# A change to a kernel

A Trainium2 kernel in raw Bass. Each change is traced through the code before it is run; then its result is given, and at the end why.

## The inputs

From the reference program:

~~~python
kernel_name = 'mk_perceiver_d1_seqx_r4_abe5f5'
~~~

The reference program's inputs, by name, type and shape:

~~~text
x: float32 [1, 128, 256]
ctx_1024: float32 [1, 12544, 256]
L0_xattn_W_q: float32 [256, 256]
L0_xattn_b_q: float32 [256]
L0_xattn_W_k: float32 [256, 256]
L0_xattn_b_k: float32 [256]
L0_xattn_W_v: float32 [256, 256]
L0_xattn_b_v: float32 [256]
L0_xattn_W_o: float32 [256, 256]
L0_xattn_b_o: float32 [256]
L0_attn_w_q: float32 [1024, 256]
L0_attn_w_kv: float32 [128, 256]
L0_attn_w_out: float32 [256, 1024]
L0_attn_ln_g: float32 [256]
L0_attn_ln_b: float32 [256]
L0_attn_lno_g: float32 [256]
L0_attn_lno_b: float32 [256]
L0_ffn_Wqkv: float32 [6, 256, 3072]
L0_ffn_q_scale: float32 [6, 64]
L0_ffn_k_scale: float32 [6, 64]
L0_ffn_Wo: float32 [6, 1024, 256]
L0_ffn_ln_g: float32 [6, 256]
L0_ffn_ln_b: float32 [6, 256]
L0_ffn_W1: float32 [6, 256, 1364]
L0_ffn_b1: float32 [6, 1364]
L0_ffn_W2: float32 [6, 682, 256]
L0_ffn_b2: float32 [6, 256]
~~~

## The kernel

This version passes the check below. Parts that the changes do not touch are left out, as marked.

~~~python
from contextlib import ExitStack
import concourse.bass as bass
import numpy as np
from concourse import mybir
F32 = mybir.dt.float32
BF16 = mybir.dt.bfloat16
I32 = mybir.dt.int32
ALU = mybir.AluOpType
ACT = mybir.ActivationFunctionType
AX_X = mybir.AxisListType.X
P = 128
D = 256
DB = D // P
S = 12544
XH, XD = 16, 16
HT = P // XD
XS = float(XD) ** -0.5
C1 = 448
# ... lines 19 to 24 stand in the diff
HP = H // 2
FF = 682
FB = -(-FF // P)
FR = FF - (FB - 1) * P
DEPTH = 6
WINDOW = 64
MQA_SCALE = float(HD) ** -1.0
QK_SCALE = 8.0
EPS = 1e-5
# ... lines 34 to 52 stand in the diff
    half = np.arange(0, HD, 2, dtype=np.float32)
    freqs = i.astype(np.float32)[:, None] * (1.0 / 10000.0 ** (half / HD)).astype(np.float32)[None, :]
    base = (half + 0.4 * HD) / (1.4 * HD)
    power = (i - P // 2) / (WINDOW // 2)
    scale = (base[None, :].astype(np.float32) ** power[:, None].astype(np.float32)).astype(np.float32)
    cos, sin = np.cos(freqs), np.sin(freqs)
    for c0, s0, sc in ((COSQ, SINQ, scale), (COSK, SINK, 1.0 / scale)):
        t[:, c0:c0 + HD] = np.concatenate([cos * sc, cos * sc], 1)
        t[:, s0:s0 + HD] = np.concatenate([-sin * sc, sin * sc], 1)
    return t
def build(nc, x, ctxT, wqT, wkT, wvT, woT, aq, akv, ao, wqkv, wo, w1, w2, cols, rows, consts, out):
    with ExitStack() as ctx:
        def sb(name, shape, dt=F32):
            return ctx.enter_context(nc.sbuf_tensor(name, shape, dt))
        known = {}
        def sem(name):
            if name not in known:
                known[name] = ctx.enter_context(nc.semaphore(name))
            return known[name]
        ps = ctx.enter_context(nc.psum_tensor("ps", [P, 8, 512], F32))
# ... lines 73 to 75 left out
        keysT = arena[:].rearrange("p (t n) -> p t n", t=DB)
        place = [0]
        def view(n, c=None):
            v = arena[:, place[0]:place[0] + n]
            place[0] += n
            return v if c is None else v.rearrange("p (g c) -> p g c", c=c)
        wqkv_s = view(DB * 3 * INNER, 3 * INNER)
        wo_s = view(HP * D, D)
        w1_s = view(DB * 2 * FF, 2 * FF)
        w2_s = view(FB * D, D)
# ... lines 86 to 108 stand in the diff
        rowv = sb("rowv", [P, ROWS])
        con = sb("con", [P, CONSTS])
        ones = sb("ones", [P, P])
        zeros = sb("zeros", [P, P])
        xt = sb("xt", [P, D])
        zt = sb("zt", [P, D])
        xn = sb("xn", [P, D])
        xn2 = sb("xn2", [P, D])
# ... lines 117 to 125 left out
        stats = sb("stats", [P, 2, 6])
        mv = sb("mv", [P, 2])
        rstd = sb("rstd", [P, 1])
        smax = sb("smax", [P, H])
        ssum = sb("ssum", [P, H])
        sinv = sb("sinv", [P, H])
        nrm = sb("nrm", [P, 2, H])
        rnrm = sb("rnrm", [P, 2, H])
        newt = sb("newt", [P, 2, H])
        rtab = sb("rtab", [P, 4, HD])
# ... lines 136 to 144 stand in the diff
        wq_s, wk_s, wv_s, wxo_s = (wx[:, n] for n in range(4))
        ident = con[:, IDENT:IDENT + P]
        shiftm = con[:, SHIFT:SHIFT + P]
        def blocks(w):
            return w.rearrange("(b p) n -> p b n", p=P)
        ctx_v = blocks(ctxT)
        def bc(v, g, c):
# ... lines 152 to 157 stand in the diff
            def load(dst, src, name):
                sp.dma_start(dst, src).then_inc(sem(name), 16)
            load(xt[:], x, "x_in")
            load(con[:], consts, "con_in")
            load(colv[:], cols, "col_in")
            load(wq_s, blocks(wqT), "wq_in")
            load(wk_s, blocks(wkT), "wk_in")
            for c in range(2):
                load(ctx1[:, c], ctx_v[:, :, c * C1:(c + 1) * C1], f"ctx1_in{c}")
# ... lines 167 to 189 stand in the diff
            w2_loads(w2[0])
            with sp.Fori(1, DEPTH) as i:
                sp.wait_ge(sem("v_projected"), i * 2)
                load(wqkv_s, blocks(wqkv[bass.ds(i, 1)].rearrange("a c n -> (a c) n")), "wqkv_in")
                sp.wait_ge(sem("attn_projected"), i + 1)
                load(wo_s, blocks(wo[bass.ds(i, 1)].rearrange("a c n -> (a c) n")), "wo_in")
                sp.wait_ge(sem("lin_projected"), i)
                load(w1_s, blocks(w1[bass.ds(i, 1)].rearrange("a c n -> (a c) n")), "w1_in")
                sp.wait_ge(sem("ffn_projected"), i)
                w2_loads(w2[bass.ds(i, 1)].rearrange("a c n -> (a c) n"))
            sp.wait_ge(sem("result"), 1)
            load(out, xn[:], "stored")
# ... lines 202 to 207 stand in the diff
            nc.gpsimd.memset(kT2[:], 0.0).then_inc(sem("mqa_keys_zero"), 1)
            nc.gpsimd.memset(warm[:, 0:1], 0.0).then_inc(sem("gelu_warm"), 1)
            nc.gpsimd.memset(warm[:, 1:2], 0.0).then_inc(sem("exp_warm"), 1)
            pool.wait_ge(sem("con_in"), 16)
            nc.gpsimd.tensor_copy(ident16[:], ident)
            for m, c0 in enumerate((CAUSAL, BAND)):
# ... lines 214 to 229 stand in the diff
            pool.wait_ge(sem("col_in"), 16)
            def layer_vectors(i):
                G = nc.gpsimd
                G.tensor_copy(fcol[:, 0:2 * DB].rearrange("p (b g) -> p g b", g=2),
                              colv[:, FG:B1A].rearrange("p (g l b) -> p g l b", g=2, b=DB)[:, :, bass.ds(i, 1), :]
                              .rearrange("p g l b -> p g (l b)"))
                G.tensor_copy(fcol[:, 2 * DB:].rearrange("p (g f) -> p g f", g=2),
                              colv[:, B1A:COLS].rearrange("p (g l f) -> p g l f", g=2, f=FB)[:, :, bass.ds(i, 1), :]
                              .rearrange("p g l f -> p g (l f)"))
                half = HD // 2
# ... lines 240 to 251 left out
        def _(pe):
            mm = nc.tensor.matmul
            def project(dst, lhsT, rhs):
                for n, (a, b) in enumerate(zip(lhsT, rhs)):
                    last = mm(dst, a, b, start=n == 0, stop=n == len(lhsT) - 1)
                return last
# ... lines 258 to 262 left out
            pe.wait_ge(sem("xq_normed"), 1)
            transpose_blocks(banks(7, 1, P), xn).then_inc(sem("xq_turned"), 1)
            pe.wait_ge(sem("wq_in"), 16)
            pe.wait_ge(sem("xqT_ready"), 1)
            for t in range(DB):
                last = project(ps[:, 6, t * P:(t + 1) * P], [wq_s[:, b, t * P:(t + 1) * P] for b in range(DB)],
                               [xT[:, b, :] for b in range(DB)])
            last.then_inc(sem("queries_projected"), 1)
            def project_keys(c, b, arrived, free=None):
                pe.wait_ge(sem(f"ctx1_in{b}"), arrived)
                if free is not None:
                    pe.wait_ge(sem("keys_kept"), free)
                for t in range(DB):
# ... lines 276 to 296 stand in the diff
                project_keys(i * 2 + 1, 1, i * 16 + 16, i * 2 + 1)
                rough_scores(i * 2, 0)
                project_keys(i * 2 + 2, 0, i * 16 + 32, i * 2 + 2)
                rough_scores(i * 2 + 1, 1)
            project_keys(N1 - 1, 1, 8 * N1, N1 - 1)
            rough_scores(N1 - 2, 0)
            rough_scores(N1 - 1, 1)
            pe.wait_ge(sem("ones_set"), 1)
            pe.wait_ge(sem("maxima_spread"), 1)
            for n in range(4):
# ... lines 307 to 327 stand in the diff
                for t in range(DB):
                    pe.wait_ge(sem("exps_ready"), c * 2 + (t + 1))
                    for h in range(t * HT, (t + 1) * HT):
                        g, j = divmod(h, 4)
                        last = mm(ps[32 * j:32 * j + VW, 4, g * P:(g + 1) * P], vaug[:, b, h, :],
                                  expd[:, b, h * P:(h + 1) * P], start=False,
                                  stop=last_step, skip_group_check=True)
# ... lines 335 to 352 stand in the diff
            pe.wait_ge(sem("xout_normed"), 1)
            transpose_blocks(banks(1, 1, P), onat).then_inc(sem("xnat_turned"), 1)
            pe.wait_ge(sem("xnatT_ready"), 1)
            pe.wait_ge(sem("wxo_in"), 16)
            project(ps[:, 2, 0:D], [xT[:, b, :] for b in range(DB)],
# ... lines 358 to 386 left out
            pe.wait_ge(sem("xa_normed"), 1)
            transpose_blocks(banks(7, 1, P), xn2).then_inc(sem("xa_turned"), 1)
            pe.wait_ge(sem("xaT_ready"), 1)
            pe.wait_ge(sem("aq_in"), 16)
# ... lines 391 to 404 left out
            with pe.Fori(0, DEPTH) as i:
                pe.wait_ge(sem("z_ready"), i * 2 + 1)
# ... lines 407 to 416 left out
                for name, n, b0 in (("k", 1, 0), ("q", 0, 2)):
                    pe.wait_ge(sem(f"{name}_rotated"), i + 1)
                    for k in range(HP):
                        src = rot[:, n * H + 2 * k:n * H + 2 * k + 2, :].rearrange("p a b -> p (a b)")
# ... lines 421 to 429 left out
                pe.wait_ge(sem("z_ready"), i * 2 + 2)
                mm(ps[:, 7, 0:P], shiftm, zt[:, P:2 * P], start=True, stop=True).then_inc(sem("z_shifted"), 1)
                pe.wait_ge(sem("f_normed"), i + 1)
                transpose_blocks(banks(0, 1, P), xn2).then_inc(sem("f_turned"), 1)
# ... lines 434 to 443 left out
                rowsof = [P] * (FB - 1) + [FR]
                project(ps[:, 5, 0:D], [uT[0:m, f, :] for f, m in enumerate(rowsof)],
                        [w2_s[0:m, f, :] for f, m in enumerate(rowsof)]).then_inc(sem("ffn_projected"), 1)
        @block.scalar
        def _(act):
            def copy(dst, src):
# ... lines 450 to 484 stand in the diff
            copy(xT[:], banks(1, 1, P)[:, 0:DB, :]).then_inc(sem("xnatT_ready"), 1)
            def attention(n4, n):
                for h in range(H):
                    if h % 4 == 0:
                        act.wait_ge(sem("bias_ready"), n4 + (h // 4 + 1))
                    last = nc.scalar.activation(probs[:, h, :], banks(4, 4, P)[:, h, :], ACT.Exp,
                                                scale=expscale[:, h:h + 1], bias=expbias[:, h:h + 1],
# ... lines 492 to 494 left out
            def turned(n4, n):
                for b in (0, 2):
                    act.wait_ge(sem("probs_turned"), n4 + (b + 1))
                    copy(probsT[:, 4 * b:4 * b + 4, :], banks(b, 1, P)).then_inc(sem("probsT_even"), 1)
                act.wait_ge(sem("weighed"), n * 2 - 1)
                copy(outT[:, 0:4, :], banks(4, 1, P)).then_inc(sem("outT_lo"), 1)
            act.wait_ge(sem("xa_turned"), 1)
            for b in range(DB):
                last = nc.scalar.activation(xT[:, b, :], ps[:, 7, b * P:(b + 1) * P], ACT.Identity,
                                            scale=colv[:, LNG + b:LNG + b + 1], bias=colv[:, LNB + b:LNB + b + 1])
            last.then_inc(sem("xaT_ready"), 1)
            act.wait_ge(sem("mqa_q_projected"), 1)
            copy(qT_s, banks(0, 2, P)).then_inc(sem("mqa_q_ready"), 1)
            attention(0, 1)
            turned(0, 1)
            with act.Fori(0, DEPTH) as i:
                act.wait_ge(sem("z_turned"), i + 1)
                copy(xT[:], banks(0, 1, P)[:, 0:DB, :]).then_inc(sem("zT_ready"), 1)
                for name, n in (("k", 1), ("q", 0), ("v", 2)):
                    for k in range(2):
                        act.wait_ge(sem(f"{name}_projected"), i * 2 + (k + 1))
                        h0 = n * H + k * HP
                        copy(qkv_s[:, h0:h0 + HP, :], banks(2 + 2 * n + k, 1, HD)).then_inc(sem(f"{name}_half_kept"), 1)
# ... lines 518 to 523 left out
                copy(kT_s[0:HD, :, 0:P], banks(0, 2, P)[0:HD]).then_inc(sem("kT_lo"), 1)
                act.wait_ge(sem("q_turned"), i + 1)
                copy(qT_s, banks(2, 2, P)).then_inc(sem("qT_ready"), 1)
                attention(i * 4 + 4, i + 2)
                act.wait_ge(sem("gelu_warm"), i + 1)
                nc.scalar.activation(warm[:, 0:1], con[:, IDENT:IDENT + 1], ACT.Gelu).then_inc(sem("gelu_warm"), 1)
                turned(i * 4 + 4, i + 2)
                act.wait_ge(sem("f_turned"), i + 1)
                for b in range(DB):
                    last = nc.scalar.activation(xT[:, b, :], ps[:, 0, b * P:(b + 1) * P], ACT.Identity,
                                                scale=fcol[:, 2 * b:2 * b + 1], bias=fcol[:, 2 * b + 1:2 * b + 2])
                last.then_inc(sem("fT_ready"), 1)
                act.wait_ge(sem("gate_projected"), i + 1)
                for f in range(FB):
                    m = P if f < FB - 1 else FR
                    nc.scalar.activation(gel[0:m, f, :], banks(3, 2, P)[0:m, f, :], ACT.Gelu,
                                         bias=fcol[0:m, 2 * DB + FB + f:2 * DB + FB + f + 1])\
                        .then_inc(sem("gelu_ready"), 1)
                act.wait_ge(sem("exp_warm"), i + 1)
                nc.scalar.activation(warm[:, 1:2], con[:, IDENT:IDENT + 1], ACT.Exp).then_inc(sem("exp_warm"), 1)
        @block.vector
        def _(dve):
            V = nc.vector
            def link(ins, name, n=1):
# ... lines 548 to 588 stand in the diff
            dve.wait_ge(sem("vaug_set"), 1)
            dve.wait_ge(sem("shift_ready"), 1)
            def step(b, n, weighed=None):
                if weighed is not None:
                    dve.wait_ge(sem("step_weighed"), weighed)
                for t in range(DB):
                    dve.wait_ge(sem("scores_ready"), n + (t + 1))
                    cut = slice(t * HT * P, (t + 1) * HT * P)
                    V.tensor_tensor(expd[:, b, cut], ps[:, 2 * t:2 * t + 2, :].rearrange("p a b -> p (a b)"),
                                    shift[:, cut], ALU.subtract).then_inc(sem("scores_shifted"), 1)
                V.tensor_copy(vaug[:, b, :, 0:XD], ps[:, 5 + b, 0:D].rearrange("p (h d) -> p h d", d=XD))\
                    .then_inc(sem("values_kept"), 1)
            step(0, 0)
            step(1, 2)
            with dve.Fori(1, N2 // 2) as i:
                for b in range(2):
                    step(b, i * 4 + 2 * b, i * 2 + (b - 1))
            dve.wait_ge(sem("xout_turned"), 1)
# ... lines 607 to 615 stand in the diff
            def attention(n4, n, negscale):
                for b in range(4):
                    dve.wait_ge(sem("sim_ready"), n4 + (b + 1))
                    hs = slice(4 * b, 4 * b + 4)
                    link(V.reduce_max(smax[:, hs], banks(4 + b, 1, P), AX_X), "sim_max", n4 + (b + 1))
                    V.tensor_tensor(expbias[:, hs], smax[:, hs], negscale[:, hs], ALU.mult)\
                        .then_inc(sem("bias_ready"), 1)
                for b in range(4):
                    hs = slice(4 * b, 4 * b + 4)
                    dve.wait_ge(sem("sim_exp"), n4 + (b + 1))
                    link(V.reciprocal(sinv[:, hs], ssum[:, hs]), "sim_inverted", n4 + (b + 1))
                    V.tensor_tensor(probs[:, hs, :], probs[:, hs, :], bc(sinv[:, hs], 4, P), ALU.mult)\
                        .then_inc(sem("probs_ready"), 1)
                for b in (1, 3):
                    dve.wait_ge(sem("probs_turned"), n4 + (b + 1))
# ... lines 631 to 638 stand in the diff
            V.tensor_copy(kT2[HD:P, P:2 * P], ps[HD:P, 2, 0:P])
# ... lines 640 to 650 stand in the diff
                    src = qkv_s[:, n * H:(n + 1) * H, :]
                    dst = rot[:, n * H:(n + 1) * H, :]
                    half = HD // 2
                    for k in range(2):
                        dve.wait_ge(sem(f"{name}_half_kept"), i * 2 + (k + 1))
                        hs = slice(k * HP, (k + 1) * HP)
                        V.tensor_tensor(dst[:, hs, :], src[:, hs, :], bg(rtab[:, 2 * n, :], HP, HD), ALU.mult)
                    V.tensor_tensor(swapped[:, :, 0:half], src[:, :, half:HD],
# ... lines 659 to 673 stand in the diff
                link(V.tensor_scalar(negscale[:], rnrm[:, 0, :], -QK_SCALE, None, ALU.mult), "scales_ready", i + 1)
                dve.wait_ge(sem("k_turned"), i + 1)
                V.tensor_copy(kT_s[HD:P, :, P:2 * P], banks(0, 2, P)[HD:P]).then_inc(sem("kT_hi"), 1)
                attention(i * 4 + 4, i + 2, negscale)
                dve.wait_ge(sem("attn_projected"), i + 2)
                V.tensor_tensor(zt[:], zt[:], ps[:, 6, 0:D], ALU.add).then_inc(sem("z_ready"), 1)
# ... lines 680 to 690 stand in the diff
                dve.wait_ge(sem("lin_projected"), i + 1)
                for f in range(FB):
                    m = P if f < FB - 1 else FR
                    dve.wait_ge(sem("gelu_ready"), i * FB + (f + 1))
                    last = V.scalar_tensor_tensor(out=uT[0:m, f, :], in0=banks(1, 2, P)[0:m, f, :],
                                                  scalar=fcol[0:m, 2 * DB + f:2 * DB + f + 1], in1=gel[0:m, f, :],
                                                  op0=ALU.add, op1=ALU.mult)
# ... lines 698 to 700 left out
                V.tensor_tensor(zt[:], zb[:], ps[:, 5, 0:D], ALU.add).then_inc(sem("z_ready"), 1)
            dve.wait_ge(sem("z_ready"), 2 * DEPTH + 1)
            V.tensor_tensor(xn[:], xt[:], zt[:], ALU.add).then_inc(sem("result"), 1)
_OUT = (P, D)
def kernel(**inputs):
# ... lines 706 to 710 left out
    def turn(w):
        return _np.ascontiguousarray(w.T)
    def cols(v, n):
        v = v.reshape(-1, v.shape[-1])
        full = _np.zeros((v.shape[0], n * P), v.dtype)
        full[:, :v.shape[1]] = v
# ... lines 717 to 723 stand in the diff
        "L0_xattn_b_v", "L0_xattn_b_o", "L0_attn_lno_g", "L0_attn_lno_b", "L0_ffn_b2",
        "L0_ffn_q_scale", "L0_ffn_k_scale")])
# ... lines 726 to 732 stand in the diff
        "w1_dram": _np.ascontiguousarray(a["L0_ffn_W1"]), "w2_dram": _np.ascontiguousarray(a["L0_ffn_W2"]),
        "cols_dram": colv, "rows_dram": rowv, "consts_dram": constants(),
# ... lines 735 to 742 left out
~~~

## The check

Each version is built for the chip and then run in the instruction-level simulator with its race detector on. The run must end, and the outputs must be finite and agree with the reference within bounds. A version can fail by a data race, a semaphore race, a deadlock, NaN or inf, wrong values, a read of memory that it has not written, or a refusal by the build. The simulator fills memory that was never written with NaN and refuses most reads of bytes that still belong to an earlier tile.

## Change 1, to the kernel above

~~~diff
--- before.py
+++ after.py
@@ -19,6 +19,12 @@
 N1 = S // C1
 C2 = 128
 N2 = S // C2
+UNIT = 2 * C2
+NU = S // UNIT
+GR = 32
+NG = D // GR
+COPIED = (0, 2, 3, 5, 7)
+DIRECT = (1, 4, 6)
 VW = XD + 1
 H, HD = 16, 64
 INNER = H * HD
@@ -34,19 +40,23 @@
 MASKED = -1e30
 NORM_FLOOR = 1e-12
 NEWTON = 3
+ROOT_STEPS = 1 + 3 * NEWTON
 ROOT_GUESS = float(0x5F3759DF)
-IDENT, SHIFT, HEADM, CAUSAL, BAND, COSQ, SINQ, COSK, SINK, CONSTS = np.cumsum(
-    [0, P, P, HT, P, P, HD, HD, HD, HD]).tolist()
+IDENT, SHIFT, HEADM, GROUPM, CAUSAL, BAND, COSQ, SINQ, COSK, SINK, CONSTS = np.cumsum(
+    [0, P, P, HT, 2, P, P, HD, HD, HD, HD]).tolist()
 BQ, BK, LNG, LNB, FG, FBIAS, B1A, B1G, COLS = np.cumsum(
     [0, DB, DB, DB, DB, DB * DEPTH, DB * DEPTH, FB * DEPTH, FB * DEPTH]).tolist()
 BV, BO, LOG, LOB, B2, QSC, KSC, ROWS = np.cumsum(
     [0, D, D, D, D, D * DEPTH, HD * DEPTH, HD * DEPTH]).tolist()
+ROW_FEATURE = np.arange(D).reshape(DB, P // GR, GR).transpose(0, 2, 1).reshape(D)
 def constants():
     t = np.zeros((P, CONSTS), np.float32)
     i = np.arange(P)
     t[:, IDENT:IDENT + P] = np.eye(P)
     t[:, SHIFT:SHIFT + P] = np.eye(P, k=1)
-    t[:, HEADM:HEADM + HT] = i[:, None] // XD == np.arange(HT)[None, :]
+    feature = ROW_FEATURE[:P]
+    t[:, HEADM:HEADM + HT] = feature[:, None] // XD == np.arange(HT)[None, :]
+    t[:, GROUPM:GROUPM + 2] = feature[:, None] % GR // XD == np.arange(2)[None, :]
     q, k = i[:, None], i[None, :]
     t[:, CAUSAL:CAUSAL + P] = np.where(k > q, MASKED, 0.0)
     t[:, BAND:BAND + P] = np.where((k > q) | (q > k + WINDOW), MASKED, 0.0)
@@ -86,23 +96,24 @@
         qkv_s = view(3 * INNER, HD)
         rot = view(2 * INNER, HD)
         squares = view(2 * INNER, HD)
+        aq_s = squares.rearrange("p g c -> p (g c)").rearrange("p (b n) -> p b n", b=DB)
         swapped = view(INNER, HD)
         qT_s = view(HP * P, P)
         kT_s = view(HP * 2 * P, 2 * P)
         assert place[0] <= DB * S
-        qbd = sb("qbd", [P, DB, HT, P])
         qbd16 = sb("qbd16", [P, DB, HT, P], BF16)
         keys16 = sb("keys16", [P, 2, DB, C1], BF16)
         ctx1 = sb("ctx1", [P, 2, DB, C1])
-        ctx2 = sb("ctx2", [P, 2, DB, C2])
-        keyst = sb("keyst", [P, 2, DB, C2])
+        ctx2 = sb("ctx2", [P, 2, DB, UNIT])
+        qstack = sb("qstack", [P, 2, NG, 2 * P], BF16)
+        kstack = sb("kstack", [P, 2, NG, UNIT], BF16)
+        queries = sb("queries", [P, DB, P])
         shift = sb("shift", [P, XH * P])
         expd = sb("expd", [P, 2, XH * P])
         vaug = sb("vaug", [P, 2, XH, VW])
         maxpart = sb("maxpart", [P, N1, XH])
         xmax = sb("xmax", [P, XH])
         wx = sb("wx", [P, 4, DB, D])
-        aq_s = sb("aq_s", [P, DB, INNER])
         akv_s = sb("akv_s", [P, DB, 2 * HD])
         ao_s = sb("ao_s", [P, HP, D])
         colv = sb("colv", [P, COLS])
@@ -136,9 +147,19 @@
         zb = sb("zb", [P, D])
         oT_s = ctx1[:].rearrange("p a b n -> p (a b n)")[:, 0:512]
         fcol = sb("fcol", [P, 2 * DB + 2 * FB])
-        onat = sb("onat", [P, D])
+        onat = queries[:].rearrange("p b q -> p (b q)")
         probs = shift[:].rearrange("p (h q) -> p h q", q=P)
-        uT = qbd[:, 0, 0:FB, :]
+        uT = ctx1[:].rearrange("p a b n -> p (a b n)")[:, 512:512 + FB * P].rearrange("p (f q) -> p f q", q=P)
+        kparts = ctx1[:].rearrange("p a b n -> p (a b n)").bitcast(BF16)[:, 0:2 * 3 * DB * UNIT].rearrange(
+            "p (u s b n) -> p u s b n", u=2, s=3, b=DB)
+        krest = keys16[:].rearrange("p a b n -> p (a b n)").bitcast(F32)[:, 0:DB * UNIT].rearrange(
+            "p (b n) -> p b n", b=DB)
+        flatstack = kstack[:].rearrange("p u g n -> p (u g n)")
+        qparts = flatstack[:, 0:3 * DB * P].rearrange("p (s b q) -> p s b q", s=3, b=DB)
+        qdiag = flatstack[:, 3 * DB * P:3 * DB * P + 3 * DB * 2 * P].rearrange("p (s b n) -> p s b n", s=3, b=DB)
+        rough = expd[:].rearrange("p a n -> p (a n)").bitcast(BF16)
+        runmax = rough[:, 0:2 * len(COPIED) * C1].rearrange("p (a n) -> p a n", a=len(COPIED))
+        copied = rough[:, 2 * len(COPIED) * C1:(2 * len(COPIED) + 4) * C1].rearrange("p (a n) -> p a n", a=2)
         probsT = expd[:, 0, :].rearrange("p (h q) -> p h q", q=P)
         outT = expd[:, 1, 0:HP * P].rearrange("p (h q) -> p h q", q=P)
         gel = expd[:, 1, HP * P:HP * P + FB * P].rearrange("p (f q) -> p f q", q=P)
@@ -152,6 +173,12 @@
             return v.unsqueeze(2).to_broadcast([P, g, c])
         def bg(v, g, c):
             return v.unsqueeze(1).to_broadcast([P, g, c])
+        def wait(eng, name, n):
+            if not isinstance(n, int) or n > 0:
+                eng.wait_ge(sem(name), n)
+        def stacked(block, half_of, dst):
+            rows_r = dst[GR * block:GR * (block + 1)]
+            return [(rows_r[:, t * NG // DB:(t + 1) * NG // DB, :], half_of[:, t, :]) for t in range(DB)]
         block = ctx.enter_context(nc.Block())
         @block.sync
         def _(sp):
@@ -167,23 +194,42 @@
             load(wv_s, blocks(wvT), "wv_in")
             load(rowv[:], rows.partition_broadcast(P), "row_in")
             load(wxo_s, blocks(woT), "wxo_in")
-            load(aq_s[:], blocks(aq), "aq_in")
             load(akv_s[:], blocks(akv), "akv_in")
+            sp.wait_ge(sem("queries_split"), 1)
+            sp.wait_ge(sem("qstack_zero"), 1)
+            for half, parts in enumerate(((0, 0, 0, 1), (2, 1, 1))):
+                for blk, s in enumerate(parts):
+                    for dst, src in (stacked(blk, qdiag[:, s], qstack[:, half])):
+                        load(dst, src, "queries_stacked")
             load(ao_s[:], blocks(ao), "ao_in")
-            for c in range(2):
-                load(ctx2[:, c], ctx_v[:, :, c * C2:(c + 1) * C2], f"ctx2_in{c}")
+            def load_values(u, b):
+                wait(sp, "values_projected", u * 2 - 2)
+                load(ctx2[:, b], ctx_v[:, :, bass.ds(u * UNIT, UNIT)], f"ctx2_in{b}")
+            load_values(0, 0)
+            load_values(1, 1)
             with sp.Fori(1, N1 // 2) as i:
                 for b in range(2):
                     sp.wait_ge(sem("keys_projected"), i * 2 + (b - 1))
                     load(ctx1[:, b], ctx_v[:, :, bass.ds(i * (2 * C1) + b * C1, C1)], f"ctx1_in{b}")
-            with sp.Fori(1, N2 // 2) as i:
+            def stack_keys(u, b):
+                sp.wait_ge(sem("part3_ready"), u + 1)
+                wait(sp, "scores_ready", u * 4 - 4)
+                for blk, s in enumerate((0, 1, 2, 0)):
+                    for dst, src in (stacked(blk, kparts[:, b, s], kstack[:, b])):
+                        load(dst, src, f"stacked{b}")
+            stack_keys(0, 0)
+            stack_keys(1, 1)
+            with sp.Fori(1, NU // 2) as i:
                 for b in range(2):
-                    sp.wait_ge(sem("values_projected"), i * 2 + (b - 1))
-                    load(ctx2[:, b], ctx_v[:, :, bass.ds(i * (2 * C2) + b * C2, C2)], f"ctx2_in{b}")
+                    load_values(i * 2 + b, b)
+                    stack_keys(i * 2 + b, b)
+            load_values(NU - 1, 0)
+            stack_keys(NU - 1, 0)
             def w2_loads(w2_i):
                 load(w2_s[:, 0:FB - 1, :], w2_i[0:(FB - 1) * P, :].rearrange("(b p) n -> p b n", p=P), "w2_in")
                 load(w2_s[0:FR, FB - 1, :], w2_i[(FB - 1) * P:FF, :], "w2_in")
-            sp.wait_ge(sem("keys_staged"), N2)
+            sp.wait_ge(sem("rest_ready"), NU)
+            load(aq_s, blocks(aq), "aq_in")
             load(wqkv_s, blocks(wqkv[0]), "wqkv_in")
             load(wo_s, blocks(wo[0]), "wo_in")
             load(w1_s, blocks(w1[0]), "w1_in")
@@ -202,6 +248,8 @@
             sp.wait_ge(sem("stored"), 16)
         @block.gpsimd
         def _(pool):
+            nc.gpsimd.memset(runmax, -3e38).then_inc(sem("runmax_set"), 1)
+            nc.gpsimd.memset(qstack[:, 1, :, :], 0.0).then_inc(sem("qstack_zero"), 1)
             nc.gpsimd.memset(ones[:], 1.0).then_inc(sem("ones_set"), 1)
             nc.gpsimd.memset(zeros[:], 0.0).then_inc(sem("zeros_set"), 1)
             nc.gpsimd.memset(vaug[:], 1.0).then_inc(sem("vaug_set"), 1)
@@ -214,16 +262,20 @@
                 for k in range(4):
                     last = nc.gpsimd.tensor_copy(masks16[:, m, k, :], con[:, c0:c0 + P])
             last.then_inc(sem("masks_ready"), 1)
-            def stage_keys(c, b, free=None):
-                if free is not None:
-                    pool.wait_ge(sem("scores_ready"), free)
-                nc.gpsimd.tensor_copy(keyst[:, b], keysT[:, :, bass.ds(c, C2)]).then_inc(sem("keys_staged"), 1)
-            pool.wait_ge(sem("keys_kept"), N1)
-            stage_keys(0, 0)
-            stage_keys(C2, 1)
-            with pool.Fori(1, N2 // 2) as i:
+            def split_keys(u, b):
+                pool.wait_ge(sem("part1_ready"), u + 1)
+                wait(pool, "part3_ready", u)
+                nc.gpsimd.tensor_tensor(krest, keysT[:, :, bass.ds(u * UNIT, UNIT)], kparts[:, b, 0], ALU.subtract)\
+                    .then_inc(sem("rest_ready"), 1)
+                pool.wait_ge(sem("part2_ready"), u + 1)
+                nc.gpsimd.tensor_tensor(kparts[:, b, 2], krest, kparts[:, b, 1], ALU.subtract)\
+                    .then_inc(sem("part3_ready"), 1)
+            split_keys(0, 0)
+            split_keys(1, 1)
+            with pool.Fori(1, NU // 2) as i:
                 for b in range(2):
-                    stage_keys(i * (2 * C2) + b * C2, b, i * 4 + (2 * b - 2))
+                    split_keys(i * 2 + b, b)
+            split_keys(NU - 1, 0)
             pool.wait_ge(sem("scores_ready"), 2 * N2)
             nc.gpsimd.memset(kT_s[:], 0.0).then_inc(sem("keys_zero"), 1)
             pool.wait_ge(sem("row_in"), 16)
@@ -276,21 +328,27 @@
                     last = project(ps[:, t, 0:C1], [wk_s[:, k, t * P:(t + 1) * P] for k in range(DB)],
                                    [ctx1[:, b, k, :] for k in range(DB)])
                 last.then_inc(sem("keys_projected"), 1)
-            def rough_scores(c, b, first=False):
-                pe.wait_ge(sem("keys_kept"), c + 1)
+            def rough_scores(c, b):
+                pe.wait_ge(sem("keys_rounded"), c + 1)
                 for hp in range(XH // 2):
-                    if not (first and hp < 2):
-                        pe.wait_ge(sem("maxima_taken"), c * 8 + (hp - 1))
+                    if hp in COPIED:
+                        a = COPIED.index(hp)
+                        b0 = 4 + 2 * ((b * len(COPIED) + a) % 2)
+                        wait(pe, "rough_copied", c * len(COPIED) + (a - 1))
+                        done = "rough_for_copy"
+                    else:
+                        b0 = 2
+                        wait(pe, "maxima_taken", c * len(DIRECT) + DIRECT.index(hp))
+                        done = "rough_for_max"
                     for k in range(2):
                         t, j = divmod(2 * hp + k, HT)
-                        last = mm(ps[:, 2 + 2 * (hp % 2) + k, 0:C1], qbd16[:, t, j, :], keys16[:, b, t, :],
-                                  start=True, stop=True)
-                    last.then_inc(sem("rough_ready"), 1)
+                        last = mm(ps[:, b0 + k, 0:C1], qbd16[:, t, j, :], keys16[:, b, t, :], start=True, stop=True)
+                    last.then_inc(sem(done), 1)
             pe.wait_ge(sem("wk_in"), 16)
             project_keys(0, 0, 16)
-            pe.wait_ge(sem("queries_rounded"), 1)
+            pe.wait_ge(sem("queries_ready"), 1)
             project_keys(1, 1, 16, 1)
-            rough_scores(0, 0, True)
+            rough_scores(0, 0)
             project_keys(2, 0, 32, 2)
             rough_scores(1, 1)
             with pe.Fori(1, N1 // 2 - 1) as i:
@@ -307,21 +365,22 @@
                 last = mm(ps[:, n, :], ones[:], expd[:, 1, n * 512:(n + 1) * 512], start=True, stop=True)
             last.then_inc(sem("shift_summed"), 1)
             pe.wait_ge(sem("zeros_set"), 1)
-            mm(ps[:, 4, :], zeros[:], qbd[:, 0, 0:4, :].rearrange("p a b -> p (a b)"), start=True, stop=False,
+            mm(ps[:, 4, :], zeros[:], shift[:, 0:512], start=True, stop=False,
                skip_group_check=True)
-            def scores(b, arrived, staged, taken=None, moved=None):
-                pe.wait_ge(sem(f"ctx2_in{b}"), arrived)
-                if moved is not None:
-                    pe.wait_ge(sem("values_kept"), moved)
-                project(ps[:, 5 + b, 0:D], [ctx2[:, b, k, :] for k in range(DB)],
+            def scores(c, j, arrived):
+                b, ub = j % 2, j // 2
+                pe.wait_ge(sem(f"ctx2_in{ub}"), arrived * 16)
+                wait(pe, "values_kept", c - 1)
+                cs = slice(b * C2, (b + 1) * C2)
+                project(ps[:, 5 + b, 0:D], [ctx2[:, ub, k, cs] for k in range(DB)],
                         [wv_s[:, k, :] for k in range(DB)]).then_inc(sem("values_projected"), 1)
-                pe.wait_ge(sem("keys_staged"), staged)
+                pe.wait_ge(sem(f"stacked{ub}"), arrived * (16 * 4 * DB))
                 for t in range(DB):
-                    if taken is not None:
-                        pe.wait_ge(sem("scores_shifted"), taken + t)
-                    for n in range(2):
-                        last = mm(ps[:, 2 * t + n, :], keyst[:, b, t, :],
-                                  qbd[:, t, 4 * n:4 * n + 4, :].rearrange("p a b -> p (a b)"), start=True, stop=True)
+                    wait(pe, "scores_shifted", c * 2 + (t - 1))
+                    for g in range(4 * t, 4 * t + 4):
+                        for part in range(2):
+                            last = mm(ps[:, g // 2, (g % 2) * 2 * P:(g % 2 + 1) * 2 * P], kstack[:, ub, g, cs],
+                                      qstack[:, part, g, :], start=part == 0, stop=part == 1)
                     last.then_inc(sem("scores_ready"), 1)
             def weigh(c, b, last_step=False):
                 pe.wait_ge(sem("values_kept"), c + 1)
@@ -335,18 +394,18 @@
                 last.then_inc(sem("step_weighed"), 1)
             pe.wait_ge(sem("wv_in"), 16)
             pe.wait_ge(sem("shift_ready"), 1)
-            scores(0, 16, 1)
-            scores(1, 16, 2, 1)
-            weigh(0, 0)
-            scores(0, 32, 3, 3, 1)
-            weigh(1, 1)
-            with pe.Fori(1, N2 // 2 - 1) as i:
-                scores(1, i * 16 + 16, i * 2 + 2, i * 4 + 1, i * 2)
-                weigh(i * 2, 0)
-                scores(0, i * 16 + 32, i * 2 + 3, i * 4 + 3, i * 2 + 1)
-                weigh(i * 2 + 1, 1)
-            scores(1, 8 * N2, N2, 2 * N2 - 3, N2 - 2)
-            weigh(N2 - 2, 0)
+            pe.wait_ge(sem("queries_stacked"), 16 * 7 * DB)
+            for c in range(4):
+                scores(c, c, 1)
+                if c:
+                    weigh(c - 1, (c - 1) % 2)
+            with pe.Fori(1, N2 // 4) as i:
+                for j in range(4):
+                    scores(i * 4 + j, j, i + 1)
+                    weigh(i * 4 + (j - 1), (j - 1) % 2)
+            for c in (N2 - 2, N2 - 1):
+                scores(c, c % 4, N2 // 4 + 1)
+                weigh(c - 1, (c - 1) % 2)
             weigh(N2 - 1, 1, True)
             pe.wait_ge(sem("xout_kept"), 1)
             transpose_blocks(banks(0, 1, P), oT_s, 4).then_inc(sem("xout_turned"), 1)
@@ -450,35 +509,61 @@
                 return nc.scalar.activation(dst, src, ACT.Copy)
             act.wait_ge(sem("xq_turned"), 1)
             copy(xT[:], banks(7, 1, P)[:, 0:DB, :]).then_inc(sem("xqT_ready"), 1)
-            act.wait_ge(sem("queries_ready"), 1)
-            copy(qbd16[:], qbd[:]).then_inc(sem("queries_rounded"), 1)
-            def keep_keys(c, b, free=None):
+            def keep_keys(c):
                 act.wait_ge(sem("keys_projected"), c + 1)
                 for t in range(DB):
-                    nc.scalar.activation(keysT[:, t, bass.ds(c * C1, C1)], ps[:, t, 0:C1], ACT.Identity,
-                                         bias=colv[:, BK + t:BK + t + 1])
-                if free is not None:
-                    act.wait_ge(sem("rough_ready"), free)
-                for t in range(DB):
-                    last = nc.scalar.activation(keys16[:, b, t, :], ps[:, t, 0:C1], ACT.Identity,
+                    last = nc.scalar.activation(keysT[:, t, bass.ds(c * C1, C1)], ps[:, t, 0:C1], ACT.Identity,
                                                 bias=colv[:, BK + t:BK + t + 1])
                 last.then_inc(sem("keys_kept"), 1)
+            def copy_rough(c, b):
+                for a in range(len(COPIED)):
+                    n = c * len(COPIED) + a
+                    buf = (b * len(COPIED) + a) % 2
+                    act.wait_ge(sem("rough_for_copy"), n + 1)
+                    wait(act, "maxima_merged", n - 1)
+                    copy(copied[:, buf].rearrange("p (k n) -> p k n", k=2), ps[:, 4 + 2 * buf:6 + 2 * buf, 0:C1])\
+                        .then_inc(sem("rough_copied"), 1)
             act.wait_ge(sem("col_in"), 16)
-            keep_keys(0, 0)
-            keep_keys(1, 1)
-            with act.Fori(1, N1 // 2) as i:
+            keep_keys(0)
+            for c in range(2):
+                keep_keys(c + 1)
+                copy_rough(c, c)
+            with act.Fori(1, N1 // 2 - 1) as i:
                 for b in range(2):
-                    keep_keys(i * 2 + b, b, i * 16 + 8 * (b - 1))
+                    keep_keys(i * 2 + (b + 1))
+                    copy_rough(i * 2 + b, b)
+            keep_keys(N1 - 1)
+            copy_rough(N1 - 2, 0)
+            copy_rough(N1 - 1, 1)
+            def first_part(u, b):
+                wait(act, f"stacked{b}", (u - b) * (8 * 4 * DB))
+                copy(kparts[:, b, 0], keysT[:, :, bass.ds(u * UNIT, UNIT)]).then_inc(sem("part1_ready"), 1)
+            def second_part(u, b):
+                act.wait_ge(sem("rest_ready"), u + 1)
+                copy(kparts[:, b, 1], krest).then_inc(sem("part2_ready"), 1)
+            for u in range(2):
+                first_part(u, u)
+                second_part(u, u)
             act.wait_ge(sem("shift_summed"), 1)
             copy(shift[:], ps[:, 0:4, :].rearrange("p a b -> p (a b)")).then_inc(sem("shift_ready"), 1)
-            def exps(b, t, n):
-                act.wait_ge(sem("scores_shifted"), n)
-                half = expd[:, b, t * HT * P:(t + 1) * HT * P]
-                nc.scalar.activation(half, half, ACT.Exp, scale=XS).then_inc(sem("exps_ready"), 1)
-            with act.Fori(0, N2 // 2) as i:
+            def exps(c, b):
+                for t in range(DB):
+                    act.wait_ge(sem("scores_shifted"), c * 2 + (t + 1))
+                    half = expd[:, b, t * HT * P:(t + 1) * HT * P]
+                    nc.scalar.activation(half, half, ACT.Exp, scale=XS).then_inc(sem("exps_ready"), 1)
+            def unit(u, b, ahead=True):
+                exps(u * 2, 0)
+                if ahead:
+                    first_part(u + 2, b)
+                exps(u * 2 + 1, 1)
+                if ahead:
+                    second_part(u + 2, b)
+            with act.Fori(0, NU // 2 - 1) as i:
                 for b in range(2):
-                    for t in range(DB):
-                        exps(b, t, i * 4 + (2 * b + t + 1))
+                    unit(i * 2 + b, b)
+            unit(NU - 3, 0)
+            unit(NU - 2, 1, False)
+            unit(NU - 1, 0, False)
             act.wait_ge(sem("step_weighed"), N2)
             copy(oT_s, ps[:, 4, :]).then_inc(sem("xout_kept"), 1)
             act.wait_ge(sem("xnat_turned"), 1)
@@ -548,41 +633,82 @@
                 ins.then_inc(sem(name), 1)
                 dve.wait_ge(sem(name), n)
             def inverse_root(y, v, a, name, n):
-                steps = 1 + 3 * NEWTON
                 link(V.tensor_scalar(y.bitcast(I32), v.bitcast(I32), -0.5, ROOT_GUESS, ALU.mult, ALU.add),
-                     name + "_newton", n * steps + 1)
+                     name, n + 1)
                 for k in range(NEWTON):
-                    link(V.tensor_tensor(a, y, y, ALU.mult), name + "_newton", n * steps + (3 * k + 2))
+                    link(V.tensor_tensor(a, y, y, ALU.mult), name, n + (3 * k + 2))
                     link(V.scalar_tensor_tensor(out=a, in0=a, scalar=-0.5, in1=v, op0=ALU.mult, op1=ALU.mult),
-                         name + "_newton", n * steps + (3 * k + 3))
+                         name, n + (3 * k + 3))
                     link(V.scalar_tensor_tensor(out=y, in0=a, scalar=1.5, in1=y, op0=ALU.add, op1=ALU.mult),
-                         name + "_newton", n * steps + (3 * k + 4))
-            def normalize(dst, src, name, n=0):
-                link(V.bn_stats(stats[:, 0, :], src), name + "_stats", n + 1)
-                link(V.bn_aggr(mv[:], stats[:, 0, :]), name + "_moments", n + 1)
-                link(V.tensor_scalar(mv[:, 1:2], mv[:, 1:2], EPS, None, ALU.add), name + "_eps", n + 1)
-                inverse_root(rstd[:], mv[:, 1:2], newt[:, 0, 0:1], name, n)
+                         name, n + (3 * k + 4))
+            def normalize(dst, src, run):
+                n = run * (3 + ROOT_STEPS)
+                link(V.bn_stats(stats[:, 0, :], src), "norm_steps", n + 1)
+                link(V.bn_aggr(mv[:], stats[:, 0, :]), "norm_steps", n + 2)
+                link(V.tensor_scalar(mv[:, 1:2], mv[:, 1:2], EPS, None, ALU.add), "norm_steps", n + 3)
+                inverse_root(rstd[:], mv[:, 1:2], newt[:, 0, 0:1], "norm_steps", n + 3)
                 return V.tensor_scalar(dst, src, mv[:, 0:1], rstd[:, 0:1], ALU.subtract, ALU.mult)
             V.memset(expscale[:], MQA_SCALE)
             V.memset(negscale[:], -MQA_SCALE)
             dve.wait_ge(sem("x_in"), 16)
-            normalize(xn[:], xt[:], "xq").then_inc(sem("xq_normed"), 1)
+            normalize(xn[:], xt[:], 0).then_inc(sem("xq_normed"), 1)
             dve.wait_ge(sem("col_in"), 16)
             dve.wait_ge(sem("con_in"), 16)
             dve.wait_ge(sem("queries_projected"), 1)
             for t in range(DB):
                 for j in range(HT):
-                    last = V.tensor_scalar(qbd[:, t, j, :], ps[:, 6, t * P:(t + 1) * P], colv[:, BQ + t:BQ + t + 1],
-                                           con[:, HEADM + j:HEADM + j + 1], ALU.add, ALU.mult)
+                    V.tensor_scalar(qbd16[:, t, j, :], ps[:, 6, t * P:(t + 1) * P], colv[:, BQ + t:BQ + t + 1],
+                                    con[:, HEADM + j:HEADM + j + 1], ALU.add, ALU.mult)
+                last = V.tensor_scalar(queries[:, t, :], ps[:, 6, t * P:(t + 1) * P], colv[:, BQ + t:BQ + t + 1],
+                                       None, ALU.add)
             last.then_inc(sem("queries_ready"), 1)
-            with dve.Fori(0, N1) as c:
+            def round_keys(c, b):
+                dve.wait_ge(sem("keys_kept"), c + 1)
+                wait(dve, "rough_for_copy", (c - 1) * len(COPIED))
+                wait(dve, "rough_for_max", (c - 1) * len(DIRECT))
+                V.tensor_copy(keys16[:, b], keysT[:, :, bass.ds(c * C1, C1)]).then_inc(sem("keys_rounded"), 1)
+            def take_maxima(c, b, more=True):
                 for hp in range(XH // 2):
-                    dve.wait_ge(sem("rough_ready"), c * 8 + (hp + 1))
-                    b0 = 2 + 2 * (hp % 2)
-                    V.reduce_max(maxpart[:, bass.ds(c, 1), 2 * hp:2 * hp + 2].rearrange("p c h -> p (c h)"),
-                                 ps[:, b0:b0 + 2, 0:C1], AX_X).then_inc(sem("maxima_taken"), 1)
-            dve.wait_ge(sem("maxima_taken"), N1 * 8)
-            link(V.reduce_max(xmax[:], maxpart[:].rearrange("p c h -> p h c"), AX_X), "xmax_ready")
+                    if hp in COPIED:
+                        a = COPIED.index(hp)
+                        n = c * len(COPIED) + a
+                        dve.wait_ge(sem("rough_copied"), n + 1)
+                        V.tensor_tensor(runmax[:, a], runmax[:, a], copied[:, (b * len(COPIED) + a) % 2], ALU.max)\
+                            .then_inc(sem("maxima_merged"), 1)
+                    else:
+                        dve.wait_ge(sem("rough_for_max"), c * len(DIRECT) + (DIRECT.index(hp) + 1))
+                        V.reduce_max(maxpart[:, bass.ds(c, 1), 2 * hp:2 * hp + 2].rearrange("p c h -> p (c h)"),
+                                     ps[:, 2:4, 0:C1], AX_X).then_inc(sem("maxima_taken"), 1)
+                    if hp == 1 and more:
+                        round_keys(c + 1, 1 - b)
+            round_keys(0, 0)
+            dve.wait_ge(sem("queries_ready"), 1)
+            left = queries
+            for part in range(3):
+                link(V.tensor_copy(qparts[:, part], left[:]), "query_part", 2 * part + 1)
+                for k in range(2):
+                    last = V.tensor_scalar(qdiag[:, part, :, k * P:(k + 1) * P], qparts[:, part],
+                                           con[:, GROUPM + k:GROUPM + k + 1], None, ALU.mult)
+                if part < 2:
+                    link(V.tensor_tensor(queries[:], queries[:], qparts[:, part], ALU.subtract),
+                         "query_part", 2 * part + 2)
+            last.then_inc(sem("queries_split"), 1)
+            dve.wait_ge(sem("runmax_set"), 1)
+            take_maxima(0, 0)
+            take_maxima(1, 1)
+            with dve.Fori(1, N1 // 2 - 1) as i:
+                for b in range(2):
+                    take_maxima(i * 2 + b, b)
+            take_maxima(N1 - 2, 0)
+            take_maxima(N1 - 1, 1, False)
+            dve.wait_ge(sem("maxima_merged"), N1 * len(COPIED))
+            for a, hp in enumerate(COPIED):
+                V.reduce_max(xmax[:, 2 * hp:2 * hp + 2], runmax[:, a].rearrange("p (k n) -> p k n", k=2), AX_X)
+            dve.wait_ge(sem("maxima_taken"), N1 * len(DIRECT))
+            for hp in DIRECT:
+                last = V.reduce_max(xmax[:, 2 * hp:2 * hp + 2],
+                                    maxpart[:, :, 2 * hp:2 * hp + 2].rearrange("p c h -> p h c"), AX_X)
+            link(last, "xmax_ready")
             for h in range(XH):
                 last = V.tensor_scalar(expd[:, 1, h * P:(h + 1) * P], ident, xmax[:, h:h + 1], None, ALU.mult)
             last.then_inc(sem("maxima_spread"), 1)
@@ -607,9 +733,9 @@
             dve.wait_ge(sem("row_in"), 16)
             oview = ps[:, 0, :].rearrange("p (h c) -> p h c", c=32)
             link(V.reciprocal(sinv[:].unsqueeze(2), oview[:, :, XD:XD + 1]), "xsum_inverted")
-            o3 = onat[:].rearrange("p (h d) -> p h d", d=XD)
+            o3 = onat.rearrange("p (h d) -> p h d", d=XD)
             link(V.tensor_tensor(o3, oview[:, :, 0:XD], bc(sinv[:], XH, XD), ALU.mult), "xout_divided")
-            V.tensor_tensor(onat[:], onat[:], rowv[:, BV:BV + D], ALU.add).then_inc(sem("xout_normed"), 1)
+            V.tensor_tensor(onat, onat, rowv[:, BV:BV + D], ALU.add).then_inc(sem("xout_normed"), 1)
             link(V.tensor_tensor(zb[:], xt[:], rowv[:, BO:BO + D], ALU.add), "xb_ready")
             dve.wait_ge(sem("xattn_projected"), 1)
             link(V.tensor_tensor(xt[:], zb[:], ps[:, 2, 0:D], ALU.add), "x1_ready")
@@ -631,8 +757,8 @@
                     V.tensor_copy(probsT[:, 4 * b:4 * b + 4, :], banks(b, 1, P)).then_inc(sem("probsT_odd"), 1)
                 dve.wait_ge(sem("weighed"), n * 2)
                 V.tensor_copy(outT[:, 4:HP, :], banks(5, 1, P)).then_inc(sem("outT_hi"), 1)
-            link(normalize(xn[:], xt[:], "x1"), "x1_normed")
-            normalize(xn2[:], xn[:], "xa").then_inc(sem("xa_normed"), 1)
+            link(normalize(xn[:], xt[:], 1), "x1_normed")
+            normalize(xn2[:], xn[:], 2).then_inc(sem("xa_normed"), 1)
             dve.wait_ge(sem("mqa_keys_zero"), 1)
             dve.wait_ge(sem("mqa_kv_projected"), 1)
             V.tensor_copy(kT2[0:HD, 0:P], ps[0:HD, 2, 0:P])
@@ -640,11 +766,11 @@
             V.tensor_copy(vmq[:], ps[:, 3, 0:HD]).then_inc(sem("mqa_kv_ready"), 1)
             attention(0, 1, negscale)
             dve.wait_ge(sem("attn_projected"), 1)
-            link(normalize(onat[:], ps[:, 6, 0:D], "ao"), "ao_normed")
-            link(V.tensor_tensor(onat[:], onat[:], rowv[:, LOG:LOG + D], ALU.mult), "ao_scaled")
+            link(normalize(onat, ps[:, 6, 0:D], 3), "ao_normed")
+            link(V.tensor_tensor(onat, onat, rowv[:, LOG:LOG + D], ALU.mult), "ao_scaled")
             link(V.tensor_tensor(zb[:], xt[:], rowv[:, LOB:LOB + D], ALU.add), "xlb_ready")
-            link(V.tensor_tensor(xt[:], zb[:], onat[:], ALU.add), "x2_ready")
-            normalize(zt[:], xt[:], "x2").then_inc(sem("z_ready"), 1)
+            link(V.tensor_tensor(xt[:], zb[:], onat, ALU.add), "x2_ready")
+            normalize(zt[:], xt[:], 4).then_inc(sem("z_ready"), 1)
             with dve.Fori(0, DEPTH) as i:
                 dve.wait_ge(sem("layer_vectors_ready"), i + 1)
                 for name, n in (("k", 1), ("q", 0)):
@@ -659,15 +785,17 @@
                                     bg(rtab[:, 2 * n + 1, 0:half], H, half), ALU.mult)
                     link(V.tensor_tensor(swapped[:, :, half:HD], src[:, :, 0:half],
                                          bg(rtab[:, 2 * n + 1, half:HD], H, half), ALU.mult),
-                         f"{name}_swapped", i + 1)
+                         f"{name}_steps", i * (3 + ROOT_STEPS) + 1)
                     added = V.tensor_tensor(dst, dst, swapped, ALU.add)
                     if name == "q":
                         added.then_inc(sem("q_rotated"), 1)
                     dve.wait_ge(sem(f"{name}_squared"), i + 1)
-                    link(V.reduce_sum(nrm[:, n, :], squares[:, n * H:(n + 1) * H, :], AX_X), f"{name}_summed", i + 1)
+                    link(V.reduce_sum(nrm[:, n, :], squares[:, n * H:(n + 1) * H, :], AX_X), f"{name}_steps",
+                         i * (3 + ROOT_STEPS) + 2)
                     link(V.tensor_scalar(nrm[:, n, :], nrm[:, n, :], NORM_FLOOR ** 2, None, ALU.max),
-                         f"{name}_floored", i + 1)
-                    inverse_root(rnrm[:, n, :], nrm[:, n, :], newt[:, n, :], name, i)
+                         f"{name}_steps", i * (3 + ROOT_STEPS) + 3)
+                    inverse_root(rnrm[:, n, :], nrm[:, n, :], newt[:, n, :], f"{name}_steps",
+                                 i * (3 + ROOT_STEPS) + 3)
                     if name == "k":
                         V.tensor_tensor(dst, dst, bc(rnrm[:, n, :], H, HD), ALU.mult).then_inc(sem("k_rotated"), 1)
                 V.tensor_scalar(expscale[:], rnrm[:, 0, :], QK_SCALE, None, ALU.mult)
@@ -680,11 +808,13 @@
                 dve.wait_ge(sem("z_ready"), i * 2 + 2)
                 V.bn_stats(stats[:, 0, :], zt[:, 0:P])
                 dve.wait_ge(sem("z_shifted"), i + 1)
-                link(V.bn_stats(stats[:, 1, :], ps[:, 7, 0:P]), "f_stats", i + 1)
+                link(V.bn_stats(stats[:, 1, :], ps[:, 7, 0:P]), "f_steps", i * (3 + ROOT_STEPS) + 1)
                 V.tensor_tensor(zb[:], zt[:], rowv[:, bass.ds(i * D + B2, D)], ALU.add).then_inc(sem("zb_ready"), 1)
-                link(V.bn_aggr(mv[:], stats[:].rearrange("p a b -> p (a b)")), "f_moments", i + 1)
-                link(V.tensor_scalar(mv[:, 1:2], mv[:, 1:2], EPS, None, ALU.add), "f_eps", i + 1)
-                inverse_root(rstd[:], mv[:, 1:2], newt[:, 0, 0:1], "f", i)
+                link(V.bn_aggr(mv[:], stats[:].rearrange("p a b -> p (a b)")), "f_steps",
+                     i * (3 + ROOT_STEPS) + 2)
+                link(V.tensor_scalar(mv[:, 1:2], mv[:, 1:2], EPS, None, ALU.add), "f_steps",
+                     i * (3 + ROOT_STEPS) + 3)
+                inverse_root(rstd[:], mv[:, 1:2], newt[:, 0, 0:1], "f_steps", i * (3 + ROOT_STEPS) + 3)
                 V.tensor_scalar(xn2[:, 0:P], zt[:, 0:P], mv[:, 0:1], rstd[:, 0:1], ALU.subtract, ALU.mult)
                 V.tensor_scalar(xn2[:, P:D], ps[:, 7, 0:P], mv[:, 0:1], rstd[:, 0:1], ALU.subtract, ALU.mult)\
                     .then_inc(sem("f_normed"), 1)
@@ -717,7 +847,7 @@
         return full.reshape(v.shape[0] * n, P).T
     b1 = a["L0_ffn_b1"]
     colv = _np.ascontiguousarray(_np.concatenate([
-        cols(a["L0_xattn_b_q"], DB), cols(a["L0_xattn_b_k"], DB), cols(a["L0_attn_ln_g"], DB),
+        cols(a["L0_xattn_b_q"][ROW_FEATURE], DB), cols(a["L0_xattn_b_k"][ROW_FEATURE], DB), cols(a["L0_attn_ln_g"], DB),
         cols(a["L0_attn_ln_b"], DB), cols(a["L0_ffn_ln_g"], DB), cols(a["L0_ffn_ln_b"], DB),
         cols(b1[:, :FF], FB), cols(b1[:, FF:], FB)], axis=1))
     rowv = _np.concatenate([a[k].reshape(-1) for k in (
@@ -726,7 +856,7 @@
     arrays = {
         "x_in_dram": _np.ascontiguousarray(a["x"][0]),
         "ctxT_dram": turn(a["ctx_1024"][0]),
-        "wqT_dram": turn(a["L0_xattn_W_q"]), "wkT_dram": turn(a["L0_xattn_W_k"]),
+        "wqT_dram": turn(a["L0_xattn_W_q"][ROW_FEATURE]), "wkT_dram": turn(a["L0_xattn_W_k"][ROW_FEATURE]),
         "wvT_dram": turn(a["L0_xattn_W_v"]), "woT_dram": turn(a["L0_xattn_W_o"]),
         "aq_dram": turn(a["L0_attn_w_q"]), "akv_dram": turn(a["L0_attn_w_kv"]), "ao_dram": turn(a["L0_attn_w_out"]),
         "wqkv_dram": _np.ascontiguousarray(a["L0_ffn_Wqkv"]), "wo_dram": _np.ascontiguousarray(a["L0_ffn_Wo"]),
~~~

### Trace

1. Hunks in order.
- Constants: UNIT=256, NU=49, NG=8, COPIED/DIRECT, GROUPM, ROW_FEATURE.
- Buffers: `qbd`, `keyst` and the old `aq_s` go. `qstack`, `kstack`, `queries`, and views over ctx1, keys16, kstack and expd arrive. `onat` and `uT` move.
- Helpers `wait` and `stacked`.
- sync: `queries_stacked`, `stacked{0,1}`, larger ctx2 loads, `aq_s` loaded late.
- gpsimd: memsets of `runmax` and `qstack[:,1]`; `split_keys`.
- tensor: rough scores use banks 2-3 (direct) and 4-7 (copied). The zeroing matmul of bank 4 now streams `shift`. `scores` uses stacked keys.
- scalar: `keep_keys`, `copy_rough`, `first_part`, `second_part`, `unit`.
- vector: merged step semaphores, `round_keys`, `take_maxima`, query split, `onat` without `[:]`.
- host: q and k rows permuted.

2. Do the views fit? ctx1 holds 1792 fp32 = 3584 bf16, and `kparts` needs 2·3·2·256=3072. keys16 gives 896 fp32, and `krest` needs 512. kstack has 4096 bf16; `qparts` 768 plus `qdiag` 1536 = 2304. expd has 8192 bf16; `runmax` 4480 plus `copied` 1792 = 6272. `uT` ends at 512+768=1280 of 1792. All fit.

3. Algebra of the stack. ROW_FEATURE puts feature g·32+r at row 4r+g. The destination `[32, 4, n]` walks r and then g, so each source row meets its group. Key blocks (0,1,2,0) meet query blocks (0,0,0,1) and then (2,1,1,zero). The products are q0k0, q0k1, q0k2, q1k0, q2k0, q1k1, q1k2, which suffices. Group g writes bank g//2 at column (g%2)·256, so head h lands at h·128, as `shift[:, cut]` expects. The two groups of one bank run one after the other, so the second group's start clears no open sum.

4. Rough phase counts. `copy_rough` n=c·5+a waits `rough_for_copy` ≥ n+1. PE waits `rough_copied` ≥ n-1 before reusing one of two bank pairs. For c=0 the first two do not wait; for c=27, a=4, n=139 it waits 138. Direct: `maxima_taken` ≥ 3c+index protects banks 2-3. `round_keys(c+1)` waits for 5c and 3c, which is all of chunk c-1, the last user of that keys16 half. Does it deadlock at c=0? `round_keys(1)` wants `keys_kept` 2. ACT runs `keep_keys(1)` before `copy_rough(0)`, and PE projects chunk 1 before `rough_scores(0, 0)`. It proceeds.

5. Second phase counts. Each `stack_keys` is 4·2 DMAs, 128 increments. `first_part(2,0)` waits (2-0)·64=128, and `first_part(3,1)` waits (3-1)·64=128. PE for unit 2 waits 2·128. `stack_keys(2,0)` waits `scores_ready` ≥ 4, which is chunks 0 and 1, both behind PE's wait for `stacked0`. So no two units' transfers share a count in flight. The last, unit 48: ACT waits 48·64=3072=24·128, and PE waits 25·128. `scores_shifted` ≥ 2c+t-1 and `values_kept` ≥ c-1 match bank reuse.

6. ACT reads `keysT` that ACT itself wrote: is that complete? `copy_rough(27)` waits `rough_for_copy`, PE waited `keys_rounded`, DVE waited `keys_kept` 28. This closes for `first_part(0, 0)`. `krest` over keys16: Pool waits `part1_ready`, which is behind the last rough matmul (hp=7 is a copied one). It closes.

7. Does `stack_keys(0, 0)` overwrite `qdiag` while the `queries_stacked` DMAs still read it? sync itself never waits on `queries_stacked`; it waits `part3_ready` ≥ 1. That chain does pass through the later full-width ctx1 loads. The Trainium skill's DMA page says the semaphore write lands only after every earlier write of that SDMA engine, across queues. With 128-partition loads on all 16 engines this covers the query transfers on the chip. A detector that ignores this could object; the case remains possible but not certain.

8. Expd reuse. DVE reads `runmax` and then writes `expd[:, 1]`. `link(last, "xmax_ready")` stands between them. ACT's `copied` writes precede through `maxima_merged`. It closes.

9. The zeroing matmul was `mm(ps[:, 4, :], zeros[:], qbd...)`, and qbd had been written and was ordered by `queries_ready`. It is now `mm(ps[:, 4, :], zeros[:], shift[:, 0:512], start=True, stop=False, ...)`. Who writes `shift` first? Only ACT: `act.wait_ge(sem("shift_summed"), 1)` then `copy(shift[:], ps[:, 0:4, :]...)` with inc `shift_ready`. On PE the order is: ones matmuls, inc `shift_summed`; wait `zeros_set`; the zeroing matmul; the definitions; wait `wv_in`; and only then `pe.wait_ge(sem("shift_ready"), 1)`.

10. Can another edge order this read? `zeros_set` comes from a Pool memset early on. `shift_summed` releases ACT just before the zeroing matmul is issued, so ACT's copy does not wait for that matmul. PE's wait on `shift_ready` stands after the read. Nothing orders the PE read of `shift[:, 0:512]` with the ACT write of the same bytes, in either direction. `probs` shares the buffer but is first written much later.

11. Values of that read: before ACT's copy the bytes are the NaN fill. Zero times NaN is NaN, and `start=True` would leave it in bank 4, where all `weigh` matmuls accumulate with `start=False`. If the copy won, the values would be finite and the product zero. So the same line is both an unordered access pair and, when PE is first, a read of unwritten bytes.

12. Remaining places. `onat` over `queries` is written after the split is long finished. The `aq_s` view of `squares` is loaded after `rest_ready` ≥ 49, when ACT and Pool have finished reading `keysT`: `part1_ready` 49 precedes Pool's last subtraction. It closes. The norm counts (3+10 per run, runs 0 to 4) follow on in order.

13. Ranking: the `shift` read in the bank 4 zeroing matmul is certain on every schedule, as an unordered pair. ACT is released at the very moment this matmul enters PE, so the two accesses overlap in time, and a data race is the expected first report. A read of unwritten bytes is the second way the same line can show. The `qdiag` reuse of step 7 is a weaker suspicion, and also a race.

Verdict before the run: it fails with a data race (chance of passing: 4 in 100).

### Result

The version read memory that it had not written, or went out of bounds.

~~~text
RuntimeError: Attempt to read data for sbuf tensor shift (id: 14) accessed memory that's uninitialized
~~~

## Trying a fix

Steps 9 to 11 found it: `sbuf tensor shift` is the moving operand `shift[:, 0:512]` of the bank 4 zeroing matmul, and "uninitialized" is step 11's NaN fill, read before ACT's copy. The repair supplies 512 written, finite columns, already ordered before PE: `expd[:, 1, 0:512]`.

~~~diff
--- before.py
+++ after.py
@@ -366,5 +366,5 @@
             last.then_inc(sem("shift_summed"), 1)
             pe.wait_ge(sem("zeros_set"), 1)
-            mm(ps[:, 4, :], zeros[:], shift[:, 0:512], start=True, stop=False,
+            mm(ps[:, 4, :], zeros[:], expd[:, 1, 0:512], start=True, stop=False,
                skip_group_check=True)
             def scores(c, j, arrived):
~~~

PE has waited for `maxima_spread` and read these same bytes in the first ones matmul, so they are written and finite. DVE next overwrites them in `step(1, 2)`, behind `scores_ready` increments that PE makes after the zeroing matmul. No count or space changes. The remaining risk is a race that the early stop hid, chiefly `stack_keys(0, 0)` over `qdiag`, for which `sync` never waits on `queries_stacked`. Chance of passing: 77 in 100.

The patched version passed the check.

The run confirms that the moving operand of the zeroing matmul was the fault, and shows no second one; the patched version was not run on a chip. The patch cures it: the new columns are written and already waited for, so it adds no wait and gives up no overlap. Moving the matmul behind PE's `shift_ready` wait, before the first `weigh`, would also do. The suspicion about `qdiag` was left unmended.

## Why change 1 failed

The checker lets a plain matmul read only bytes that have been written, even where they are multiplied by zero, so the operand's first write must be ordered before the matmul. Before the change the operand was `qbd`, written by DVE before `queries_ready`, on which ACT's rounding and PE's `queries_rounded` wait rested.

On a chip nothing orders the two either. The engines are unsynchronized, and bank 4 would receive zero times whatever the bytes hold: harmless if finite, NaN if the leftover bits are NaN or inf, and every `weigh` accumulates on it. Such harm is possible, depends on the leftover contents, and was not run.

The trace in hindsight. Steps 9 to 11 hold and decide the case; step 13 ranked the symptoms wrongly. It said the accesses "overlap in time, and a data race is the expected first report". Not checked was which access comes first. PE has only the already met `zeros_set` wait before the matmul, while ACT must first see `shift_summed` and then copy 2048 columns, and no printed line writes `shift` earlier. The printed order of the two queues showed this before the run.

Step 10 speaks of a pair unordered in either direction, which holds, but with no earlier writer the initialization check has its own ground to stop at the read.

Step 7's doubt about `qdiag` did not decide the case: the patched version has the same lines and passed, which settles nothing about the chip. Its chip argument rests on the strongly ordered semaphore write in the Trainium skill's DMA page.

To carry over. When a dummy operand, even one multiplied by zero, is switched to another buffer, find that buffer's first writer and the reader's wait for it. If the read is issued before the only write has begun, forecast a read of unwritten memory ahead of a data race.
